# A change to a kernel

A Trainium2 kernel in raw Bass. Each change is traced through the code before it is run; then its result is given, and at the end why.

## The inputs

From the reference program:

~~~python
kernel_name = 'mk_adaln_ffn_d1_seqx_r4_66b874'
~~~

The reference program's inputs, by name, type and shape:

~~~text
x: float32 [4, 512, 512]
cond_2048: float32 [4, 512]
L0_cond_W_emb: float32 [512, 1024]
L0_cond_b_emb: float32 [1024]
L0_cond_g_norm: float32 [512]
L0_cond_W_qkv: float32 [512, 1536]
L0_cond_g_q: float32 [32]
L0_cond_g_k: float32 [32]
L0_cond_W_out: float32 [512, 512]
L0_ffn_ln1_w: float32 [512]
L0_ffn_ln2_w: float32 [512]
L0_ffn_kv_d_w: float32 [512, 128]
L0_ffn_q_d_w: float32 [512, 128]
L0_ffn_k_u_w: float32 [128, 256]
L0_ffn_v_u_w: float32 [128, 512]
L0_ffn_q_u_w: float32 [128, 256]
L0_ffn_rope_k_w: float32 [512, 256]
L0_ffn_rope_q_w: float32 [128, 256]
L0_ffn_o_w: float32 [512, 512]
L0_ffn_sh_gate: float32 [512, 256]
L0_ffn_sh_up: float32 [512, 256]
L0_ffn_sh_down: float32 [256, 512]
L0_ffn_r_gate: float32 [7, 512, 256]
L0_ffn_r_up: float32 [7, 512, 256]
L0_ffn_r_down: float32 [7, 256, 512]
L0_ffn_router_w: float32 [512, 7]
L0_ffn_router_b: float32 [7]
~~~

## The kernel

This version passes the check below. Parts that the changes do not touch are left out, as marked.

~~~python
from contextlib import ExitStack
import math
import numpy as np
import concourse.bass as bass
from concourse import mybir
F32 = mybir.dt.float32
F32R = mybir.dt.float32r
I32 = mybir.dt.int32
ALU = mybir.AluOpType
ACT = mybir.ActivationFunctionType
AX = mybir.AxisListType
P = 128
B, S, D = 4, 512, 512
NT, NC = S // P, D // P
H, DH = 16, 32
RD = DH // 2
# ... lines 17 to 20 left out
HPG, NG = P // DH, H * DH // P
# ... lines 22 to 29 left out
NPR = H // 2
HALF = P // 2
# ... lines 32 to 45 left out
def before_heads(j):
    keys = [key for part in normalize(j) for key in part] + [("x", j, c) for c in range(NC)]
    square, norm, scale = normalize(j + 1)
    for n in range(2 * NT):
        keys += [("qk", j, n)] + ([("hsum", j, n - 1)] if n else [])
        keys += {2: square, 5: norm, 6: scale}.get(n, [])
# ... lines 52 to 57 stand in the diff
    i, j, after, at = k - 1, k + 1, k + 2, {}
    def put(steps, keys):
        for m, key in zip(steps, keys):
            at.setdefault(m, []).append(key)
    each = lambda kind, b, n: [(kind, b, x) for x in range(n)]
    turns = lambda b, g: [("turn", b, g, c) for c in "kq"]
# ... lines 64 to 92 left out
    if j < NB and phase(j) == 1:
# ... lines 94 to 96 left out
        put((26, 30, 33, 39) if k == B - 2 else (39, 47, 55, 59), each("v", j, NT))
        for g in range(NG):
            late = 3 if k == 0 and g == 0 else 0
            put((28, 29) if g == 0 and k else (33, 34) if g == 0 else (30 + 8 * g, 31 + 8 * g), hscales(j, g))
# ... lines 101 to 111 stand in the diff
            put((40, 41, 42, 43) if k == 0 else (24, 25, 28, 29), square)
            put((44, 45, 46, 47), norm)
            put((51, 52, 53, 54), scale)
# ... lines 115 to 127 left out
    if k == NB - 1:
        put((56,), [("upto", k)])
        put(range(50, 50 + NC + NI), [("ws", n) for n in range(NC + NI)])
    return at
# ... lines 132 to 137 stand in the diff
    if engine == "ACT":
# ... lines 139 to 145 stand in the diff
        for m in range(STEPS_H):
            for key in BESIDE[k].get(m, ()):
                at.setdefault(k * STEPS_H + m + later(engine, key), []).append(key)
    assert max(at) < NSTEPS
    return at
LAG_VALUE, LAG_LO, LAG_W2 = 1, 1, -2
# ... lines 152 to 174 left out
for M_ in range(NSTEPS):
    IN_ORDER += [("max", max_turn(M_))] if max_turn(M_) else []
    IN_ORDER += BESIDE[M_ // STEPS_H].get(M_ % STEPS_H, [])
# ... lines 178 to 186 stand in the diff
NROUTED = (2 * B * S - NR) // P + NR
NTILES = NSHARED + NROUTED
# ... lines 189 to 196 left out
SMALL_AT, TILES_AT, TILES_SIZE = 1152, 8160, 24576
WEIGHTS_AT, SBUF_END = TILES_AT + TILES_SIZE, 229344
class Ring:
    def __init__(self, name, sem, banks, no=None):
        self.banks, self.n, self.no = banks, len(banks), no
        self.full = [sem(f"{name}_full{i}") for i in range(self.n)]
        self.free = [sem(f"{name}_free{i}") for i in range(self.n)]
    def item(self, m):
        return self.no[m] if self.no else m
    def bank(self, m):
        return self.banks[self.item(m) % self.n]
    def wait_free(self, eng, m):
        m = self.item(m)
        if m >= self.n:
            eng.wait_ge(self.free[m % self.n], m // self.n)
    def wait_full(self, eng, m):
        m = self.item(m)
        eng.wait_ge(self.full[m % self.n], m // self.n + 1)
    def wait_read(self, eng, m):
        m = self.item(m)
        eng.wait_ge(self.free[m % self.n], m // self.n + 1)
    def filled(self, ins, m):
        ins.then_inc(self.full[self.item(m) % self.n], 1)
    def cleared(self, ins, m):
        ins.then_inc(self.free[self.item(m) % self.n], 1)
def build(nc, x_d, cond_d, wemb_d, bemb_d, gnorm_d, wqkv_d, gq_d, gk_d, wout_d, ln1_d, ln2_d, kvd_d,
          qd_d, ku_d, vu_d, qu_d, rk_d, rq_d, ow_d, gate_d, up_d, down_d, rw_d, rb_d, cos_d, sin_d,
          out_d):
    dram = lambda name, shape: nc.dram_tensor(name, shape, F32, kind="Internal").ap()
    x1_s = dram("x1_s", (B, P, NT, D))
    acc_s = dram("acc_s", (B * S + SPARE, D))
# ... lines 228 to 234 stand in the diff
        psum = ctx.enter_context(nc.psum_tensor("psum", [P, 8, 512], F32))
        at = lambda name, where, shape, dt=F32: nc.alloc_sbuf_tensor_at(name, shape, dt, offset=where)
        class Strip:
            def __init__(self, where):
                self.where = where
            def __call__(self, name, shape, dt=F32):
                t = at(name, self.where, shape, dt)
                self.where += -(-math.prod(shape[1:]) * 4 // 32) * 32
                return t
# ... lines 244 to 261 left out
        assert small.where <= TILES_AT
        heads_ = Strip(TILES_AT)
# ... lines 264 to 269 stand in the diff
        hth, htl = tiles("tile_h_hi", [P, 2, NI, P], F32R), tiles("tile_h_lo", [P, 2, NI, P], F32R)
        sg, hv = tiles("tile_gate", [P, 2, INNER]), tiles("tile_h", [P, 2, INNER])
        yb = tiles("tile_y", [P, 2, D])
        assert tiles.where == TILES_AT + TILES_SIZE
        first = Strip(WEIGHTS_AT)
        w1h, w1l = first("w1_hi", [P, NC, 3 * D], F32R), first("w1_lo", [P, NC, 3 * D], F32R)
        w1_raw = at("w1_raw", first.where - 4 * NC * 3 * D, [P, NC, 3 * D])
        o1h, o1l = first("wout_hi", [P, NC, D], F32R), first("wout_lo", [P, NC, D], F32R)
        o1_raw = at("wout_raw", first.where - 4 * NC * D, [P, NC, D])
        second = Strip(WEIGHTS_AT)
# ... lines 280 to 286 stand in the diff
        ln2row = second("ln2_row", [P, D])
        assert second.where <= first.where
        rest = Strip(first.where)
        split = rest("split", [P, 4, S], F32R)
        probs = rest("probs", [P, NX, S])
        vals = [rest(f"vals{n}", [P, NT, H, VW]) for n in range(2)]
        vs = rest("vs", [P, 2, S])
# ... lines 294 to 297 left out
        ev = rest("o_pair", [P, S])
        mrow = rest("max_rows", [P, P], F32R)
        yt = rest("yt", [P, NT, D])
# ... lines 301 to 310 stand in the diff
        erh, erl = last_("routed_hi", [P, NR, NC + NI, 512], F32R), last_("routed_lo", [P, NR, NC + NI, 512], F32R)
        ew_size = 4 * (NC + NI) * 512
        er_lo_at = last_.where - NR * ew_size
# ... lines 314 to 321 left out
        work.where = last_.where - ew_size * 2 * NR + 4 * 2 * NT * P
# ... lines 323 to 331 left out
        part = work("part", [P, 2, 2, B * NT])
        ones = work("ones", [P, P])
        upto, tok1 = work("upto", [P, P]), work("token_plus_1", [P, B * NT])
# ... lines 335 to 338 left out
        v_ld, v2_ld = sem("vectors_loaded"), sem("small_tables_loaded")
# ... lines 340 to 349 left out
        o2_ld, o2_hi, o2_lo = (sem(f"wo_{x}") for x in ("loaded", "hi_ready", "lo_ready"))
        x_ld, x_sq, x_n = sem("x_loaded"), sem("x_squares"), sem("x_normalized")
# ... lines 352 to 361 stand in the diff
        sums_ld, heads_mv = [sem(f"prob_sums_loaded{i}") for i in range(2)], sem("odd_pair_moved")
        inv_ok, inv_st, inv_ld = sem("sums_inverted"), sem("inverse_sums_stored"), sem("inverse_sums_loaded")
# ... lines 364 to 367 left out
        ring = Ring("ring", sem, (0, 1), RING_NO)
# ... lines 369 to 374 left out
        xg_ld, y_st = ([sem(f"tile_{x}{i}") for i in range(2)] for x in ("rows_loaded", "stored"))
        xg_got, y_added = ([sem(f"tile_{x}{i}") for i in range(2)] for x in ("rows_gathered", "added"))
        t_mm, x_hi, x_lo = (sem(f"tile_{x}") for x in ("turned", "x_hi", "x_lo"))
# ... lines 378 to 404 left out
        W2_D, W2_KU, W2_Q, W2_VU = 0, 2048, 2304, 2816
        W2_LOADS = {41: (0, 1), 44: (2,), 49: (3, 4), 52: (5, 6)}
        W2_CUT = [(n * 512, 512) for n in range(6)] + [(3072, 256)]
        def wait_stack(eng, p):
            eng.wait_ge(stack_ld[p % 4], 96 * (p // 4 + (1 if p % 4 else 2)))
# ... lines 410 to 412 left out
        def _(sp):
            def split_no(j, g):
# ... lines 415 to 438 stand in the diff
            def place_first(c):
                for role in FIRST_PARTS[c]:
                    sp.dma_start(stack[DH * role:DH * role + DH, FIRST_SIDE[c], 0, :].bitcast(F32),
                                 split[0:DH, FIRST_PARTS[c][role], :].bitcast(F32)).then_inc(stack_ld[0], 16)
            def place_rows(p):
                ring.wait_read(sp, ("max", p))
                at_ = p % 4 * 2
                sp.dma_start(stack[XSTACK:XSTACK + 1, 0, at_:at_ + 2, :].bitcast(F32).rearrange("a h (t c) -> a (h t) c", c=P),
                             mrow[DH * (p % 2):DH * (p % 2) + 2 * NT, :].bitcast(F32)).then_inc(rows_ld[p % 2], 16)
            def take_sums(k, p):
                n = NPR * k + p
                o.wait_read(sp, n)
                src = ev if p % 2 else raw[:, p // 2 % 2, :]
                for side in range(2):
                    row = HALF * side + DH
                    to = HALF * side + DH * (p % 2)
                    sp.dma_start(rden[to:to + DH, :], src[row:row + 1, :]).then_inc(sums_ld[p % 2], 16)
                if p % 2:
                    sp.wait_ge(sums_ld[0], 32 * (n // 2 + 1))
                    for side in range(2):
                        to = HALF * side + DH
                        sp.dma_start(raw[to:to + DH, p // 2 % 2, :],
                                     ev[HALF * side:HALF * side + DH, :]).then_inc(heads_mv, 16)
            def store_inverse(k, c):
                sp.wait_ge(inv_ok, NC * k + c + 1)
                sp.dma_start(inv_s.rearrange("h (d n) -> (h d) n", d=DH), rden[:, :]).then_inc(inv_st, 16)
            def load_inverse(k, c):
# ... lines 466 to 468 left out
                sp.dma_start(inv[:, :], inv_s.unsqueeze(1).broadcast_to([HPG, DH, S])).then_inc(inv_ld, 16)
            def load_x(j):
                if j:
                    ring.wait_full(sp, ("x", j - 1, NC - 1))
                if j < B:
                    src = x_d[j].rearrange("(t p) n -> p t n", p=P)
                else:
                    src = x1_s[j - B]
# ... lines 477 to 482 left out
            def load_x1(i):
                if i > B:
                    ring.wait_full(sp, ("x2", i - 1, NC - 1))
# ... lines 486 to 507 left out
            for row, rows, src in ((16, 8, bemb_d), (24, 4, gnorm_d), (28, 4, ln1_d)):
                sp.dma_start(vrow[row:row + rows, :], src.rearrange("(c p) -> c p", p=P)).then_inc(v_ld, 16)
            for row, src in ((32, gq_d), (33, gk_d)):
                sp.dma_start(vrow[row:row + 1, :].rearrange("a (h d) -> a h d", d=DH),
                             src.rearrange("(a d) -> a d", a=1).unsqueeze(1).broadcast_to([1, HPG, DH])).then_inc(v_ld, 16)
            load_x(0)
            for n in range(2):
                sp.dma_start(wemb[:, 2 * n:2 * n + 2, :],
# ... lines 516 to 523 stand in the diff
            sp.wait_ge(c_ok, CONSTANTS)
            for t_ in (acc_s, acc2_s, x2_s):
                sp.dma_start(t_[B * S:, :], oh[:, 0, :].bitcast(F32)).then_inc(spare_set, 16)
# ... lines 527 to 538 left out
            for k in range(NB):
                i, j = k - 1, k + 1
                for m in range(STEPS_H):
# ... lines 542 to 547 left out
                            store_inverse(*key[1:])
                        elif key[0] == "inverse_in":
                            load_inverse(*key[1:])
# ... lines 551 to 556 stand in the diff
                    if i >= B and m == 20:
                        load_y(i)
                    if B <= k < LAST and m == 61:
# ... lines 560 to 568 left out
                    if k == B - 2 and m in W2_LOADS:
                        if m == min(W2_LOADS):
                            ring.wait_full(sp, ("v", B - 1, NT - 1))
                        for n in W2_LOADS[m]:
                            to, width, src = w2_parts[n]
                            if to < W2_KU:
                                out = w2_raw[:, 0:W2_KU].rearrange("p (c n) -> p c n", c=NC)[:, :, to:to + width]
                                sp.dma_start(out, src.rearrange("(c p) n -> p c n", p=P)).then_inc(w2_ld, 16)
                            else:
                                sp.dma_start(w2_raw[:, to:to + width], src).then_inc(w2_ld, 16)
                    if k == B and m == 54:
                        ring.wait_full(sp, ("out", B - 1, NT - 1))
                        sp.dma_start(o2_raw[:, :, :], ow_d.rearrange("(c p) n -> p c n", p=P)).then_inc(o2_ld, 16)
                        sp.dma_start(ln2row[:, :], ln2_d.rearrange("(a n) -> a n", a=1).broadcast_to([P, D])).then_inc(o2_ld, 16)
# ... lines 583 to 645 left out
        def _(pe):
            def three(out, lhs, rhs, ready=None):
                n = len(lhs)
                for i, ((ah, al), (bh, bl)) in enumerate(zip(lhs, rhs)):
                    if ready:
                        ready(i)
                    nc.tensor.matmul(out, ah, bh, start=(i == 0), stop=False)
                    nc.tensor.matmul(out, al, bh, start=False, stop=False)
                    last = nc.tensor.matmul(out, ah, bl, start=False, stop=(i == n - 1))
                return last
            def turn(key, src):
# ... lines 657 to 660 left out
            def product(key, lhs, rhs, ready=None):
                ring.wait_free(pe, key)
                n = rhs[0][0].shape[-1]
                ring.filled(three(psum[:, ring.bank(key), 0:n], lhs, rhs, ready), key)
            def first_chunk_ready(c):
                pe.wait_ge(v_lo, VALUE_NO["x", 0, c] + 1)
                pe.wait_ge(w1_lo, c + 1)
            def chans():
                return [(xh[:, c, :], xl[:, c, :]) for c in range(NC)]
            def tokens(t):
                return [(xh[:, c, t * P:(t + 1) * P], xl[:, c, t * P:(t + 1) * P]) for c in range(NC)]
            def o_tokens(t):
                return [(oh[:, c, t * P:(t + 1) * P], ol[:, c, t * P:(t + 1) * P]) for c in range(NC)]
            def w1(at_, n):
                return [(w1h[:, c, at_:at_ + n], w1l[:, c, at_:at_ + n]) for c in range(NC)]
            def w2(at_, n):
# ... lines 677 to 684 stand in the diff
                    c, = at_
                    if c == 0:
                        pe.wait_ge(x_n, NT * (j + 1))
                    turn(key, lambda t: xt[:, t, c * P:(c + 1) * P])
                elif kind == "kv_d":
# ... lines 690 to 693 left out
                    product(key, w2d(0, P), chans())
                elif kind == "q_d":
# ... lines 696 to 726 stand in the diff
                    p, = at_
                    o.wait_read(pe, NPR * j + p)
# ... lines 729 to 734 left out
                elif kind == "turn_o":
                    c, = at_
                    for p in (2 * c, 2 * c + 1):
                        ring.wait_read(pe, ("back", j, p))
                    turn(key, lambda t: oc[:, t, :])
                elif kind == "out":
                    t, = at_
                    if t == 0:
                        pe.wait_ge(o_lo, sum(b <= j for b, c in DIVIDED))
                        if j == LAST:
                            ring.wait_read(pe, ("turn_o", j, NC - 1))
# ... lines 746 to 756 left out
                elif kind == "upto":
                    pe.wait_ge(ones_ok, 1)
                    ring.wait_free(pe, key)
                    bank = ring.bank(key)
# ... lines 761 to 792 left out
            def scores_t(M):
# ... lines 794 to 800 left out
                bank = sk.bank(M)
# ... lines 802 to 967 left out
        def _(act):
            def copy(out, src):
                return nc.scalar.activation(out, src, ACT.Copy)
            def bank_of(key):
                ring.wait_full(act, key)
                return psum[:, ring.bank(key), :]
            def hi_of(key, out):
                copy(out, bank_of(key)).then_inc(hi_ok, 1)
            def hi_of_value(key, out):
                n = VALUE_NO[key]
                act.wait_ge(v_ok, n + 1)
                copy(out, vs[:, n % 2, :]).then_inc(v_hi, 1)
            def beside(key):
                kind, j, *at_ = key
                if kind == "square":
                    t, = at_
                    if t == 0:
# ... lines 985 to 988 left out
                    act.wait_ge(lg_ok, before(key, "router") // 2)
# ... lines 990 to 1009 left out
                elif kind == "kv_d":
                    hi_of(key, kqh[:, 0, :])
                elif kind == "q_d":
                    hi_of(key, kqh[:, 1, :])
# ... lines 1014 to 1029 stand in the diff
                        act.wait_ge(pv_mm, STEPS_H * (j - 1))
                    ring.cleared(copy(vals[j % 2][:, t, :, 0:DH], bank_of(key).rearrange("p (h d) -> p h d", d=DH)), key)
                elif kind == "turn":
# ... lines 1033 to 1035 left out
                    if NG * j + g:
                        act.wait_ge({"k": k_st, "q": q_st}[c], 16 * (NG * j + g))
# ... lines 1038 to 1041 left out
                elif kind == "o_split":
# ... lines 1043 to 1048 left out
                    copy(oh[:, c, :], raw[:, c % 2, :]).then_inc(o_hi, 1)
# ... lines 1050 to 1052 left out
            def place_first(c):
                for role in FIRST_PARTS[c]:
                    act.dma_start(stack[DH * role:DH * role + DH, FIRST_SIDE[c], 1, :].bitcast(F32),
                                  split[2 * DH:3 * DH, FIRST_PARTS[c][role], :].bitcast(F32)).then_inc(stack_ld[0], 16)
# ... lines 1057 to 1059 left out
            def pair_out(p):
                act.wait_ge(pv_mm, STEPS_P * (p + 1))
                if p % 2:
                    act.wait_ge(sums_ld[1], 32 * (p // 2))
                    act.wait_ge(heads_mv, 32 * (p // 2))
                    to = ev
                else:
                    if p >= 4:
                        act.wait_ge(o_lo, p // 2 - 1)
                    to = raw[:, p // 2 % 2, :]
# ... lines 1070 to 1190 left out
        def _(pool):
# ... lines 1192 to 1206 left out
            def lo_of_value(key, hi, out):
                n = VALUE_NO[key]
                pool.wait_ge(v_hi, n + 1)
                nc.gpsimd.tensor_tensor(out, vs[:, n % 2, :], hi.bitcast(F32), ALU.subtract).then_inc(v_lo, 1)
            def beside(key):
# ... lines 1212 to 1217 left out
                elif kind == "qk" and j < B:
# ... lines 1219 to 1222 left out
                    if n >= 2:
                        pool.wait_ge(hsum, n - 1)
                    if at_[0] == 0:
# ... lines 1226 to 1240 stand in the diff
                    nc.gpsimd.tensor_tensor(ol[:, c, :], raw[:, c % 2, :], oh[:, c, :].bitcast(F32),
                                            ALU.subtract).then_inc(o_lo, 1)
                elif kind == "out" and j >= B:
# ... lines 1244 to 1247 left out
                    nc.gpsimd.tensor_tensor(yt[:, t, :], yt[:, t, :], res[:, t, :], ALU.add).then_inc(acc_ok, 1)
            def weights(key):
                kind, n = key
                if kind == "wo1":
                    pool.wait_ge(o1_hi, n + 1)
                    nc.gpsimd.tensor_tensor(o1l[:, n, :], o1_raw[:, n, :], o1h[:, n, :].bitcast(F32),
                                            ALU.subtract).then_inc(o1_lo, 1)
                elif kind == "w2":
                    at_, width = W2_CUT[n]
                    pool.wait_ge(w2_hi, n + 1)
                    nc.gpsimd.tensor_tensor(w2l[:, at_:at_ + width], w2_raw[:, at_:at_ + width],
                                            w2h[:, at_:at_ + width].bitcast(F32), ALU.subtract).then_inc(w2_lo, 1)
                elif kind == "wo2":
                    pool.wait_ge(o2_hi, n + 1)
                    nc.gpsimd.tensor_tensor(o2l[:, n, :], o2_raw[:, n, :], o2h[:, n, :].bitcast(F32),
                                            ALU.subtract).then_inc(o2_lo, 1)
                else:
                    pool.wait_ge(es_hi, n + 1)
                    nc.gpsimd.tensor_tensor(esl[:, n, :], es_raw[:, n, :], esh[:, n, :].bitcast(F32),
                                            ALU.subtract).then_inc(es_lo, 1)
# ... lines 1268 to 1326 left out
        def _(dve):
# ... lines 1328 to 1350 left out
            def lo_of(key, hi, out):
                dve.wait_ge(hi_ok, HI_NO[key] + 1)
                ring.cleared(V.tensor_tensor(out, psum[:, ring.bank(key), :], hi.bitcast(F32), ALU.subtract), key)
            def value(key, s1, s2):
# ... lines 1355 to 1358 left out
                src = psum[:, ring.bank(key), :]
# ... lines 1360 to 1365 left out
            def beside(key):
# ... lines 1367 to 1372 left out
                elif kind == "scale":
                    t, = at_
                    V.tensor_scalar(xt[:, t, :], xt[:, t, :], rst[:, 0, t:t + 1], None, ALU.mult).then_inc(x_n, 1)
# ... lines 1376 to 1387 left out
                elif kind == "hsum":
# ... lines 1389 to 1392 left out
                    V.tensor_reduce(ssh[:, t, c * H:(c + 1) * H], vs[:, n % 2, :].rearrange("p (h d) -> p h d", d=DH),
                                    AX.X, ALU.add).then_inc(hsum, 1)
# ... lines 1395 to 1399 left out
                elif kind == "hscale":
                    g, c = at_
                    col = (D if c == "k" else 0) + g * P
# ... lines 1403 to 1425 stand in the diff
                        value(key, gqk[:, 0:1], None)
                    else:
# ... lines 1428 to 1437 left out
                elif kind == "divide":
# ... lines 1439 to 1441 left out
                    V.tensor_tensor(raw[:, c % 2, :], raw[:, c % 2, :], inv[:, :], ALU.mult).then_inc(o_div, 1)
                elif kind == "back":
                    p, = at_
                    ring.wait_full(dve, key)
                    src = psum[:, ring.bank(key), :].rearrange("p (t a d) -> p t a d", a=2, d=HALF)
                    r = rden[:, p % 2 * 2 * NT:(p % 2 + 1) * 2 * NT].rearrange("p (t a) -> p t a", a=2)
                    link(V.reciprocal(r, src[:, :, :, DH]))
                    to = oc.rearrange("p t (a o d) -> p t a o d", o=2, d=DH)[:, :, :, p % 2]
# ... lines 1450 to 1475 left out
                elif kind == "upto":
                    ring.wait_full(dve, key)
                    bank = ring.bank(key)
# ... lines 1479 to 1514 left out
            V.memset(psum[DH:HALF, o.banks[0], :], 0.0).then_inc(m_ok, 1)
# ... lines 1516 to 1522 left out
            for c in range(NC):
                dve.wait_ge(w1_hi, c + 1)
                V.tensor_tensor(w1l[:, c, :], w1_raw[:, c, :], w1h[:, c, :].bitcast(F32), ALU.subtract).then_inc(w1_lo, 1)
# ... lines 1526 to 1528 left out
            link(V.scalar_tensor_tensor(out=modall[:, :, 0:NC], in0=modall[:, :, 0:NC], scalar=1.0,
                                        in1=vcol[:, 24:24 + NC].unsqueeze(1).broadcast_to([P, B, NC]),
                                        op0=ALU.add, op1=ALU.mult))
            dve.wait_ge(r_ok, 2)
# ... lines 1533 to 1539 stand in the diff
                    V.tensor_tensor(rwl[:, :, :], rwt[:, :, :], rwh[:, :, :].bitcast(F32), ALU.subtract).then_inc(rw_lo, 1)
            for M in range(LEAD):
                maximum(M)
            for M in range(NSTEPS):
                if M + LEAD < NSTEPS:
                    maximum(M + LEAD)
                if M < NSTEPS:
                    k, m = divmod(M, STEPS_H)
                    for key in DVE_STEPS.get(M, ()):
                        if key[0] == "w2":
                            n = key[1]
                            if n < NC:
                                dve.wait_ge(w2_ld, 7 * 16)
                                w = w2_raw[:, n * 512:(n + 1) * 512]
                                V.tensor_scalar(w, w, vcol[:, 28 + n:29 + n], None, ALU.mult).then_inc(w2_sc, 1)
# ... lines 1555 to 1559 left out
            def lo_of_x(i):
                dve.wait_ge(x_hi, i + 1)
                V.tensor_tensor(xtl[:, i % 2].rearrange("p c t -> p (c t)"), psum[:, XB[i % 2], :],
                                xth[:, i % 2].rearrange("p c t -> p (c t)").bitcast(F32), ALU.subtract).then_inc(x_lo, 1)
            def hidden(i):
# ... lines 1565 to 1568 left out
                V.tensor_tensor(hv[:, q, :], psum[:, GB[q], INNER:], sg[:, q, :], ALU.mult).then_inc(h_v, 1)
# ... lines 1570 to 1600 left out
            def choose_second():
# ... lines 1602 to 1604 left out
                for d in (1, 2, 4, 8):
                    src, at_ = counts[at_], 2 if at_ == 1 else 1
                    glink(V.tensor_tensor(counts[at_][:, 8:, :], src[:, 8:, :], src[:, 8 - d:8 - d + B * NT, :], ALU.add))
                assert glink.n == STEP_COUNTED
            def weigh_and_place():
# ... lines 1610 to 1622 left out
                for d in (1, 2, 4):
                    src, at_ = ends[at_], 2 if at_ == 1 else 1
# ... lines 1625 to 1745 left out
            for b in range(B):
                dve.wait_ge(sum_ld[b], 16)
                for t in range(NT):
                    V.tensor_tensor(sum1[:, b, t, :], sum1[:, b, t, :], sum2[:, b, t, :], ALU.add).then_inc(summed, 1)
_INS = ['x', 'cond_2048', 'L0_cond_W_emb', 'L0_cond_b_emb', 'L0_cond_g_norm', 'L0_cond_W_qkv', 'L0_cond_g_q',
        'L0_cond_g_k', 'L0_cond_W_out', 'L0_ffn_ln1_w', 'L0_ffn_ln2_w', 'L0_ffn_kv_d_w', 'L0_ffn_q_d_w',
        'L0_ffn_k_u_w', 'L0_ffn_v_u_w', 'L0_ffn_q_u_w', 'L0_ffn_rope_k_w', 'L0_ffn_rope_q_w', 'L0_ffn_o_w',
        'gate', 'up', 'down', 'L0_ffn_router_w', 'L0_ffn_router_b', 'rope_cos', 'rope_sin']
def rope_tables():
# ... lines 1755 to 1762 stand in the diff
    data = dict(inputs)
    for name in ("gate", "up", "down"):
        shared = np.asarray(inputs[f"L0_ffn_sh_{name}"])[None]
        data[name] = np.concatenate([shared, np.asarray(inputs[f"L0_ffn_r_{name}"])], axis=0)
    data["rope_cos"], data["rope_sin"] = rope_tables()
    nc = bacc.Bacc("TRN2", target_bir_lowering=False, num_devices=1,
                   dynamic_dma_scratch_size=1024)
    arrays, args = {}, []
    for name in _INS:
        a = np.ascontiguousarray(data[name])
# ... lines 1773 to 1778 left out
~~~

## The check

Each version is built for the chip and then run in the instruction-level simulator with its race detector on. The run must end, and the outputs must be finite and agree with the reference within bounds. A version can fail by a data race, a semaphore race, a deadlock, NaN or inf, wrong values, a read of memory that it has not written, or a refusal by the build. The simulator fills memory that was never written with NaN and refuses most reads of bytes that still belong to an earlier tile.

## Change 1, to the kernel above

~~~diff
--- before.py
+++ after.py
@@ -52,6 +52,8 @@
     keys += [("hsum", j, 2 * NT - 1)] + [("hnorm", j, n) for n in range(4)] + [("hscale", j, 0, c) for c in "kq"]
     keys += [("v", j, t) for t in range(NT - 1)] + [("turn", j, 0, c) for c in "qk"] + [("v", j, NT - 1)]
     return keys + [("hscale", j, 1, c) for c in "kq"] + [("turn", j, 1, c) for c in "qk"]
+PARTS = (("k", 0), ("k", 1), ("k", 2), ("k", 3), ("q", 0), ("q", 1), ("q", 2), ("q", 3))
+PART_STEPS, ROT_STEPS, V_STEPS = (6, 8, 10, 12, 15, 17, 18, 20), (14, 23), (26, 35, 38, 42)
 def by_turns(k, p):
     return k == NB - 1 and p >= NPR - 2
 def beside_heads(k):
@@ -101,11 +103,9 @@
             put((32 + 8 * g + late, 34 + 8 * g + late), turns(j, g))
     elif j < NB:
         put((1, 4), [("kv_d", j), ("q_d", j)])
-        for n in range(2 * NT):
-            put((6 + 2 * n, 7 + 2 * n), [("qk", j, n), ("rope", j, n)])
-        put((23, 27, 35, 39), each("v", j, NT))
-        for g, m in enumerate(((30, 32), (37, 40), (45, 48), (55, 56))):
-            put(m, turns(j, g))
+        put(PART_STEPS, each("part", j, len(PARTS)))
+        put(ROT_STEPS, [("rot", j, c) for c in "kq"])
+        put(V_STEPS, each("v", j, NT))
     if after < NB:
         square, norm, scale = normalize(after)
         if phase(j) == 1:
@@ -132,6 +132,8 @@
 FIRST = before_heads(0)
 BESIDE = [beside_heads(k) for k in range(NB)]
 LAST = NB - 1
+def is_plain(key):
+    return key[0] == "part" and PARTS[key[2]][1] < 2
 def is_value(key):
     return key[0] in ("x", "turn") and key[1] < B and key[-1] != "k"
 def later(engine, key):
@@ -139,7 +141,7 @@
         return LAG_VALUE if is_value(key) else 0
     if key[0] == "w2":
         return LAG_W2
-    return LAG_LO if key[0] in ("x", "turn", "kv_d", "q_d", "x2") and not is_value(key) else 0
+    return LAG_LO if is_plain(key) or key[0] in ("x", "turn", "kv_d", "q_d", "x2") and not is_value(key) else 0
 def steps_of(engine):
     at = {}
     for k in range(NB):
@@ -178,9 +180,9 @@
 IN_ORDER += AFTER
 def numbered(kinds):
     return {key: n for n, key in enumerate(x for x in IN_ORDER if kinds(x))}
-RING_NO = numbered(lambda x: x[0] in ("max", "x", "qk", "v", "turn", "kv_d", "q_d", "back", "turn_o", "out", "x2", "router", "upto"))
+RING_NO = numbered(lambda x: x[0] in ("max", "x", "qk", "part", "v", "turn", "kv_d", "q_d", "back", "turn_o", "out", "x2", "router", "upto"))
 VALUE_NO = numbered(is_value)
-HI_NO = numbered(lambda x: x[0] in ("kv_d", "q_d", "turn_o", "x2") or x[0] in ("x", "turn") and x not in VALUE_NO)
+HI_NO = numbered(lambda x: is_plain(x) or x[0] in ("kv_d", "q_d", "turn_o", "x2") or x[0] in ("x", "turn") and x not in VALUE_NO)
 DIVIDED = [(k, c) for k in range(NB) for c in range(NC) if not by_turns(k, 2 * c)]
 NV = len(VALUE_NO)
 NSHARED = B * NT
@@ -228,7 +230,7 @@
     acc2_s = dram("acc2_s", (B * S + SPARE, D))
     x2_s = dram("x2_s", (B * S + SPARE, D))
     by_batch = lambda t: t[0:B * S].rearrange("(b t p) n -> b p t n", t=NT, p=P)
-    split_s = dram("split_s", (NG, P, 4, S))
+    split_s = dram("split_s", (2, NG, P, 4, S))
     inv_s = dram("inverse_s", (HPG, S))
     with ExitStack() as ctx:
         sem = lambda name: ctx.enter_context(nc.semaphore(name))
@@ -264,6 +266,9 @@
         qk = heads_("qk", [P, NT, 2 * D])
         xt = heads_("xt", [P, NT, D])
         assert heads_.where == TILES_AT + TILES_SIZE
+        turned = Strip(TILES_AT)
+        rope, terms = turned("rope", [P, 2, S]), turned("rope_terms", [P, 4, S])
+        assert turned.where <= TILES_AT + 4 * NT * 2 * D
         tiles = Strip(TILES_AT)
         xg = tiles("tile_rows", [P, 2, D])
         xth, xtl = tiles("tile_x_hi", [P, 2, NC, P], F32R), tiles("tile_x_lo", [P, 2, NC, P], F32R)
@@ -280,7 +285,6 @@
         w2h, w2l = second("w2_hi", [P, 3328], F32R), second("w2_lo", [P, 3328], F32R)
         w2_raw = at("w2_raw", second.where - 4 * 3328, [P, 3328])
         kqh, kql = second("kq_hi", [P, 2, S], F32R), second("kq_lo", [P, 2, S], F32R)
-        rp = second("rope_in", [P, 2, H * RD])
         o2h, o2l = second("wo_hi", [P, NC, D], F32R), second("wo_lo", [P, NC, D], F32R)
         o2_raw = at("wo_raw", second.where - 4 * NC * D, [P, NC, D])
         res = second("res", [P, NT, D])
@@ -301,10 +305,9 @@
         xh, xl = rest("xh", [P, NC, S], F32R), rest("xl", [P, NC, S], F32R)
         junk = rest("junk", [P, S])
         ssh = rest("ssh", [P, NT, 2 * H])
-        rope = rest("rope", [P, 2, NT, RD])
         rwt = yt[:, 0, 0:NC * NE].rearrange("p (c e) -> p c e", e=NE)
         vrow = junk[:, 0:P]
-        wemb = at("w_emb", rest.where - 4 * (2 * NT * RD + NT * 2 * H + S + 2 * NC * S), [P, NC, 2 * D])
+        wemb = at("w_emb", rest.where - 4 * (NT * 2 * H + S + 2 * NC * S), [P, NC, 2 * D])
         last_ = Strip(WEIGHTS_AT)
         esh, esl = last_("shared_hi", [P, NC + NI, 512], F32R), last_("shared_lo", [P, NC + NI, 512], F32R)
         es_raw = at("shared_raw", WEIGHTS_AT + 4 * (NC + NI) * 512, [P, NC + NI, 512])
@@ -352,10 +355,11 @@
         h_sq, h_n = sem("h_squares"), sem("h_normalized")
         hi_ok = sem("hi_of_psum")
         v_ok, v_hi, v_lo = sem("value_ready"), sem("value_hi"), sem("value_lo")
-        qk_ok = sem("qk_copied")
         hsq, hsum = sem("head_squares"), sem("head_square_sums")
         h_sc = sem("heads_scaled")
-        rot_in, rot, rot_add = sem("rotary_inputs"), sem("rotary_terms"), sem("rotary_added")
+        rope_ld, rot, rot_add = sem("rope_tables_loaded"), sem("rotary_terms"), sem("rotary_added")
+        rot_hi, rot_lo = sem("rotated_hi"), sem("rotated_lo")
+        part_st = [sem(f"parts_stored{i}") for i in range(2)]
         k_st, q_st = sem("split_k_stored"), sem("split_q_stored")
         stack_ld, rows_ld = [sem(f"stack_loaded{i}") for i in range(4)], [sem(f"max_rows_loaded{i}") for i in range(2)]
         pv_mm = sem("pv_products")
@@ -415,24 +419,39 @@
                 return NG * j + g + 1
             def store_k(j, g):
                 ring.wait_read(sp, ("turn", j, g, "k"))
-                if j:
+                if j >= 2:
                     for a in range(2):
-                        wait_stack(sp, NPR * (j - 1) + 2 * g + a)
-                sp.dma_start(split_s[g][:, 2:4], split[:, 2:4, :].bitcast(F32)).then_inc(k_st, 16)
+                        wait_stack(sp, NPR * (j - 2) + 2 * g + a)
+                sp.dma_start(split_s[j % 2, g][:, 2:4], split[:, 2:4, :].bitcast(F32)).then_inc(k_st, 16)
             def store_q(j, g):
-                if j < B:
-                    sp.wait_ge(v_lo, VALUE_NO["turn", j, g, "q"] + 1)
+                sp.wait_ge(v_lo, VALUE_NO["turn", j, g, "q"] + 1)
+                sp.dma_start(split_s[j % 2, g][:, 0:2], split[:, 0:2, :].bitcast(F32)).then_inc(q_st, 16)
+            def store_part(j, n):
+                c, a = PARTS[n]
+                if n == 0:
+                    for p in range(NPR):
+                        wait_stack(sp, NPR * (j - 2) + p)
+                if a < 2:
+                    ring.wait_read(sp, ("part", j, n))
                 else:
-                    ring.wait_read(sp, ("turn", j, g, "q"))
-                sp.dma_start(split_s[g][:, 0:2], split[:, 0:2, :].bitcast(F32)).then_inc(q_st, 16)
+                    sp.wait_ge(rot_lo, 4 * (j - B) + 2 * "kq".index(c) + a - 1)
+                heads, rows = ((slice(8 * a, 8 * a + 8), slice(0, RD)) if a < 2 else
+                               (slice(0, H), slice(RD + RD // 2 * (a - 2), RD + RD // 2 * (a - 1))))
+                to = split_s[j % 2].rearrange("g (h p) c t -> (g h) p c t", p=DH)
+                role = 2 * "qk".index(c)
+                sp.dma_start(to[heads, rows, role:role + 2, :],
+                             split[:, n % 2 * 2:n % 2 * 2 + 2, :].bitcast(F32)).then_inc(part_st[n % 2], 16)
             def load_pair(k, q):
                 p = NPR * k + q
                 if p >= 4:
                     sk.wait_full(sp, STEPS_P * (p - 4) + STEPS_P - 1)
-                src = split_s[q // 2].rearrange("(h p) c t -> p c h t", p=DH)
+                src = split_s[k % 2, q // 2].rearrange("(h p) c t -> p c h t", p=DH)
                 heads, at_ = slice(q % 2, HPG, 2), p % 4 * 2
                 for n, (stored, parts) in enumerate(((k_st, (2, 2, 3)), (q_st, (0, 1, 0)))):
-                    sp.wait_ge(stored, 16 * split_no(k, q // 2))
+                    if k < B:
+                        sp.wait_ge(stored, 16 * split_no(k, q // 2))
+                    else:
+                        sp.wait_ge(part_st[n], 16 * len(PARTS) // 2 * (k - B + 1))
                     for role, c in enumerate(parts):
                         sp.dma_start(stack[DH * role:DH * role + DH, 1 - n, at_:at_ + 2, :].bitcast(F32),
                                      src[:, c, heads, :]).then_inc(stack_ld[p % 4], 16)
@@ -516,8 +535,6 @@
                              wemb_d.rearrange("(k p) n -> p k n", p=P)[:, 2 * n:2 * n + 2]).then_inc(wemb_ld, 16)
             for c in range(NC):
                 sp.dma_start(w1_raw[:, c, :], wqkv_d[c * P:(c + 1) * P, :]).then_inc(w1_ld[c // 2], 16)
-            sp.dma_start(rope[:, 0], cos_d.rearrange("(t p) r -> p t r", p=P)).then_inc(v2_ld, 16)
-            sp.dma_start(rope[:, 1], sin_d.rearrange("(t p) r -> p t r", p=P)).then_inc(v2_ld, 16)
             sp.dma_start(rwt[:, :, 0:NR], rw_d.rearrange("(c p) e -> p c e", p=P)).then_inc(v2_ld, 16)
             sp.dma_start(rb[:, 0:NR], rb_d.rearrange("(a e) -> a e", a=1).broadcast_to([P, NR])).then_inc(v2_ld, 16)
             sp.dma_start(o1_raw[:, :, :], wout_d.rearrange("(c p) n -> p c n", p=P)).then_inc(o1_ld, 16)
@@ -551,6 +568,17 @@
                     for key in BESIDE[k].get(m - 2, ()):
                         if key[0] == "turn":
                             {"k": store_k, "q": store_q}[key[3]](*key[1:3])
+                        if is_plain(key):
+                            store_part(*key[1:])
+                    for key in BESIDE[k].get(m - 4, ()):
+                        if key[0] == "rot":
+                            for n, part in enumerate(PARTS):
+                                if part[0] == key[2] and part[1] >= 2:
+                                    store_part(key[1], n)
+                    if k == B - 1 and m == 2:
+                        ring.wait_full(sp, ("turn", B - 1, NG - 1, "q"))
+                        for n, src in enumerate((cos_d, sin_d)):
+                            sp.dma_start(rope[:, n, :], src).then_inc(rope_ld, 16)
                     for next_, q in loads_at(m):
                         if k + next_ < NB and (k or m):
                             load_pair(k + next_, q)
@@ -677,8 +705,10 @@
                 return w2h[:, at_:at_ + n], w2l[:, at_:at_ + n]
             def w2d(at_, n):
                 return [w2(W2_D + c * 512 + at_, n) for c in range(NC)]
-            def latent(n, t):
-                return kqh[:, n, t * P:(t + 1) * P], kql[:, n, t * P:(t + 1) * P]
+            def latent(n, at_):
+                return kqh[:, n, at_], kql[:, n, at_]
+            def rotary(at_, half):
+                return [w[:, at_:at_ + H * RD].rearrange("p (h a d) -> p a h d", h=H, a=2)[:, half] for w in (w2h, w2l)]
             def beside(key):
                 kind, j, *at_ = key
                 if kind == "x":
@@ -696,31 +726,29 @@
                     product(key, w2d(P, P), chans())
                 elif kind == "qk":
                     t, c = divmod(at_[0], 2)
-                    if j < B:
-                        if at_[0] == 0 and j:
-                            pe.wait_ge(v_lo, VALUE_NO["x", j, NC - 1] + 1)
-                        product(key, tokens(t), w1(c * D, D), None if at_[0] or j else first_chunk_ready)
-                    elif c == 0:
-                        if t == 0:
-                            for x in ("kv_d", "q_d"):
-                                ring.wait_read(pe, (x, j))
-                        product(key, [latent(1, t)], [w2(W2_Q, 512)])
+                    if at_[0] == 0 and j:
+                        pe.wait_ge(v_lo, VALUE_NO["x", j, NC - 1] + 1)
+                    product(key, tokens(t), w1(c * D, D), None if at_[0] or j else first_chunk_ready)
+                elif kind == "part":
+                    if at_[0] == 0:
+                        for x in ("kv_d", "q_d"):
+                            ring.wait_read(pe, (x, j))
+                    c, a = PARTS[at_[0]]
+                    if a < 2:
+                        product(key, [w2((W2_KU if c == "k" else W2_Q) + a * P, P)], [latent("kq".index(c), slice(0, S))])
+                    elif c == "k":
+                        product(key, [rotary(W2_D + n * 512 + 256, a - 2) for n in range(NC)], chans())
                     else:
-                        ring.wait_free(pe, key)
-                        three(psum[:, ring.bank(key), 0:256], [latent(0, t)], [w2(W2_KU, 256)])
-                        ring.filled(three(psum[:, ring.bank(key), 256:512], tokens(t), w2d(256, 256)), key)
+                        product(key, [rotary(W2_Q + 256, a - 2)], [latent(1, slice(0, S))])
                 elif kind == "v":
                     t, = at_
                     if j < B:
                         product(key, tokens(t), w1(2 * D, D))
                     else:
-                        product(key, [latent(0, t)], [w2(W2_VU, 512)])
+                        product(key, [latent(0, slice(t * P, t * P + P))], [w2(W2_VU, 512)])
                 elif kind == "turn":
                     g, c = at_
-                    if j < B:
-                        pe.wait_ge(h_sc, 2 * NG * j + 2 * g + (1 if c == "k" else 2))
-                    elif g == 0 and c == "k":
-                        pe.wait_ge(rot_add, 2 * NT * (j - B + 1))
+                    pe.wait_ge(h_sc, 2 * NG * j + 2 * g + (1 if c == "k" else 2))
                     col = (D if c == "k" else 0) + g * P
                     turn(key, lambda t: qk[:, t, col:col + P])
                 elif kind == "back":
@@ -977,6 +1005,13 @@
                 n = VALUE_NO[key]
                 act.wait_ge(v_ok, n + 1)
                 copy(out, vs[:, n % 2, :]).then_inc(v_hi, 1)
+            def split_free(j, n):
+                if j == B:
+                    for stored in (k_st, q_st):
+                        act.wait_ge(stored, 16 * NG * B)
+                stores = len(PARTS) // 2 * (j - B) + n // 2
+                if stores:
+                    act.wait_ge(part_st[n % 2], 16 * stores)
             def beside(key):
                 kind, j, *at_ = key
                 if kind == "square":
@@ -1014,16 +1049,18 @@
                 elif kind == "qk":
                     n, = at_
                     t, c = divmod(n, 2)
-                    if j < B:
-                        ring.cleared(copy(qk[:, t, c * D:(c + 1) * D], bank_of(key)), key)
-                    else:
-                        bank = bank_of(key)
-                        copy(qk[:, t, c * D:(c + 1) * D].rearrange("p (h d) -> p h d", d=DH)[:, :, 0:RD],
-                             bank[:, 0:H * RD].rearrange("p (h d) -> p h d", d=RD)).then_inc(qk_ok, 1)
-                        n += 2 * NT * (j - B)
-                        if n >= 2:
-                            act.wait_ge(rot, n - 1)
-                        ring.cleared(copy(rp[:, c, :], bank[:, H * RD:]), key)
+                    ring.cleared(copy(qk[:, t, c * D:(c + 1) * D], bank_of(key)), key)
+                elif kind == "part":
+                    if is_plain(key):
+                        split_free(j, at_[0])
+                        hi_of(key, split[:, at_[0] % 2 * 2, :])
+                elif kind == "rot":
+                    c, = at_
+                    for a in range(2):
+                        n = PARTS.index((c, 2 + a))
+                        split_free(j, n)
+                        act.wait_ge(rot_add, 4 * (j - B) + 2 * "kq".index(c) + a + 1)
+                        copy(split[:, n % 2 * 2, :], terms[:, 2 * a, :]).then_inc(rot_hi, 1)
                 elif kind == "v":
                     t, = at_
                     if j >= 2:
@@ -1226,15 +1263,18 @@
                         pool.wait_ge(v_lo, sum(x in VALUE_NO for x in IN_ORDER[:IN_ORDER.index(key)]))
                     src = qk[:, t, c * D:(c + 1) * D]
                     nc.gpsimd.tensor_tensor(vs[:, n % 2, :], src, src, ALU.mult).then_inc(hsq, 1)
-                elif kind == "rope":
-                    n, = at_
-                    t, c = divmod(n, 2)
-                    n += 2 * NT * (j - B)
-                    pool.wait_ge(rot, n + 1)
-                    r = lambda a: vs[:, n % 2, a * 256:(a + 1) * 256].rearrange("p (h d) -> p h d", d=RD)
-                    nc.gpsimd.tensor_tensor(
-                        qk[:, t, c * D:(c + 1) * D].rearrange("p (h d) -> p h d", d=DH)[:, :, RD:DH],
-                        r(0), r(1), ALU.add).then_inc(rot_add, 1)
+                elif kind == "rot":
+                    c, = at_
+                    n = 4 * (j - B) + 2 * "kq".index(c)
+                    pool.wait_ge(rot, 2 * n + 4)
+                    for a, op in enumerate((ALU.subtract, ALU.add)):
+                        nc.gpsimd.tensor_tensor(terms[:, 2 * a, :], terms[:, 2 * a, :], terms[:, 2 * a + 1, :],
+                                                op).then_inc(rot_add, 1)
+                    for a in range(2):
+                        at_ = PARTS.index((c, 2 + a)) % 2 * 2
+                        pool.wait_ge(rot_hi, n + a + 1)
+                        nc.gpsimd.tensor_tensor(split[:, at_ + 1, :], terms[:, 2 * a, :], split[:, at_, :].bitcast(F32),
+                                                ALU.subtract).then_inc(rot_lo, 1)
                 elif kind == "o_split":
                     c, = at_
                     pool.wait_ge(o_hi, NC * j + c + 1)
@@ -1403,23 +1443,23 @@
                     x = qk[:, :, col:col + P].rearrange("p t (h d) -> p t h d", d=DH)
                     r = rsh[:, 0, :].rearrange("p (t x) -> p t x", t=NT)[:, :, col // DH:col // DH + HPG]
                     V.tensor_tensor(x, x, r.unsqueeze(3).broadcast_to([P, NT, HPG, DH]), ALU.mult).then_inc(h_sc, 1)
-                elif kind == "rope":
-                    n, = at_
-                    t, c = divmod(n, 2)
-                    ring.wait_read(dve, ("qk", j, n))
-                    n += 2 * NT * (j - B)
-                    if n >= 2:
-                        dve.wait_ge(rot_add, n - 1)
+                elif kind == "part":
+                    c, a = PARTS[at_[0]]
+                    if a < 2:
+                        to = at_[0] % 2 * 2
+                        lo_of(key, split[:, to, :], split[:, to + 1, :])
                     else:
-                        dve.wait_ge(v_lo, NV)
-                    x = rp[:, c, :].rearrange("p (h d) -> p h d", d=RD)
-                    t1 = vs[:, n % 2, 0:256].rearrange("p (h d) -> p h d", d=RD)
-                    t2 = vs[:, n % 2, 256:512].rearrange("p (h d) -> p h d", d=RD)
-                    wide = lambda a, w: a.unsqueeze(1).broadcast_to([P, H, w])
-                    V.tensor_tensor(t1, x, wide(rope[:, 0, t, :], RD), ALU.mult)
-                    V.tensor_tensor(t2[:, :, 0:RD // 2], x[:, :, RD // 2:RD], wide(rope[:, 1, t, 0:RD // 2], RD // 2), ALU.mult)
-                    V.tensor_tensor(t2[:, :, RD // 2:RD], x[:, :, 0:RD // 2], wide(rope[:, 1, t, RD // 2:RD], RD // 2),
-                                    ALU.mult).then_inc(rot, 1)
+                        ring.wait_full(dve, key)
+                        n = 4 * (j - B) + 2 * "kq".index(c) + a - 2
+                        if a == 2:
+                            dve.wait_ge(rot_lo, n)
+                            if j == B:
+                                dve.wait_ge(rope_ld, 32)
+                        bank = psum[:, ring.bank(key), :]
+                        V.tensor_tensor(terms[:, a * 2 - 4, :], bank, rope[:, 0, :], ALU.mult).then_inc(rot, 1)
+                        V.tensor_tensor(terms[:, 7 - 2 * a, :], bank, rope[:, 1, :], ALU.mult).then_inc(rot, 1)
+                        dve.wait_ge(rot, 2 * n + 2)
+                        dve.sem_inc(ring.free[RING_NO[key] % 2], 1)
                 elif kind == "turn":
                     g, c = at_
                     if c == "q" and j < B:
@@ -1533,7 +1573,7 @@
             for key in FIRST[3 * NT:]:
                 beside(key)
                 if key == ("hnorm", 0, 3):
-                    dve.wait_ge(v2_ld, 64)
+                    dve.wait_ge(v2_ld, 32)
                     dve.sem_inc(rw_ok, 1)
                 if key == ("turn", 0, 0, "k"):
                     dve.wait_ge(rw_hi, 1)
@@ -1755,8 +1795,7 @@
     half = RD // 2
     freq = (1.0 / np.float32(10000.0) ** (np.arange(0, RD, 2, dtype=np.float32) / np.float32(RD))).astype(np.float32)
     ang = np.outer(np.arange(S, dtype=np.float32), freq).astype(np.float32)
-    cos, sin = np.cos(ang), np.sin(ang)
-    return (np.concatenate([cos, cos], 1).astype(np.float32), np.concatenate([-sin, sin], 1).astype(np.float32))
+    return tuple(np.tile(f(ang).T, (H, 1)).astype(np.float32) for f in (np.cos, np.sin))
 def kernel(**inputs):
     import concourse.bacc as bacc
     from concourse.bass_utils import run_bass_kernel_spmd as run
~~~

### Trace

1. Inventory, in diff order.
- Schedule: `PARTS`, `PART_STEPS`, `ROT_STEPS`, `V_STEPS` replace the phase-2 `qk`, `rope` and `turn` keys.
- `is_plain` enters `later` and `HI_NO`; `part` enters `RING_NO`.
- DRAM `split_s` gains a leading 2.
- `rope` and `terms` overlay `TILES_AT`; `rp` and the old `rope` go; `wemb` is re-based.
- Semaphores: `qk_ok` and `rot_in` go; `rope_ld`, `rot_hi`, `rot_lo`, `part_st[2]` come.
- SP: `store_k`, `store_q`, new `store_part`, `load_pair`, the rope load, the `v2_ld` loads.
- PE: `rotary`, `part`, `v`, `turn`.
- ACT: `split_free`, `part`, `rot`. Pool: `rot`. DVE: `part`, and the `v2_ld` wait of 32.
- Host: the tables become 128 rows by 512.

2. Overlay space. `rope` is 2*512*4 = 4096 bytes and `terms` 8192, together 12288. The bound is 4*4*2*512 = 16384, the size of `qk`. With `xt` at 8192, the two fill `TILES_SIZE` = 24576, so `qk` begins at `TILES_AT`. The assertion holds. `wemb` loses 2*NT*RD words in its offset exactly as `rest` loses the old `rope`, so it still starts at `xh`.

3. Does the rope load overwrite `qk` while it is still read? It is issued at k = 3, m = 2, after `ring.wait_full(sp, ("turn", B - 1, NG - 1, "q"))`. That turn belongs to BESIDE[2], step 58, and is the last read of `qk`. The Trainium skill says matmuls complete in program order, so the earlier turns are finished too. The scaling and squares precede those turns through `h_sc`. Later phase-2 keys no longer write `qk`. DVE waits `rope_ld` for 32, two loads of 16. This place closes.

4. `v2_ld`: two rope loads were removed from four printed ones, leaving the router weight and bias loads, 2*16 = 32. The new wait of 32 agrees.

5. `split_s` addressing. Viewed as `(g h) p c t`, it has 16 heads of 32 rows. Plain part a covers heads 8a to 8a+7, rows 0 to 15: 128 rows. Part a = 2 covers rows 16 to 23 and a = 3 rows 24 to 31 of all 16 heads: 128 each. Roles are 0 for q and 2 for k, two planes each. The SBUF source steps partitions only in dim 0, and the multi-dim side is DRAM. Every byte is covered by eight stores, four on each `part_st`, matching `16 * len(PARTS) // 2 * (k - B + 1)` = 64 for k = 4.

6. Rotary arithmetic. Part 2 (x1) fills `terms[0]` with x1*cos and `terms[3]` with x1*sin; part 3 (x2) fills `terms[2]` with x2*cos and `terms[1]` with x2*sin. Pool makes `terms[0] - terms[1]` and `terms[2] + terms[3]`. That is the rotation. Pool waits `rot` for 2n + 4: for k at j = 4, n = 0, this is 4, after four DVE products. For q, n = 4 and the wait is 12; the preceding `rot` total is 4 per pair of parts, so 8 after q, not 12. Recount: `n = 4 * (j - B) + 2 * "kq".index(c)` gives 2 for q, so the wait is 8. It agrees.

7. Slots in `split`. Part n uses planes `n % 2 * 2` and the next one. Part 4 therefore shares its slot with parts 0 and 2. `split_free(j, n)` guards this: `stores = len(PARTS) // 2 * (j - B) + n // 2`, then `act.wait_ge(part_st[n % 2], 16 * stores)`. By hand for j = 4: n = 0 waits for none, n = 2 for 16, n = 4 for 32, n = 6 for 48. On `part_st[0]`, 32 needs the stores of parts 0 and 2 both finished.

8. When does SP issue those stores? A plain part is stored at `BESIDE[k].get(m - 2)`, a rotated one at `BESIDE[k].get(m - 4)` of its `rot` key. From `PART_STEPS` = 6, 8, 10, 12, 15, 17, 18, 20 and `ROT_STEPS` = 14, 23:
- parts 0 and 1: SP steps 8 and 10;
- part 4 (q, 0), step 15: SP step 17;
- `rot` k, step 14, hence parts 2 and 3: SP step 18;
- part 5, step 17: SP step 19.
So SP takes part 4 before parts 2 and 3.

9. Can SP pass part 4 without its data? `store_part(4, 4)` has a = 0 and executes `ring.wait_read(sp, ("part", j, n))` before its DMA. That wait needs the `free` increment of this ring item. It comes from DVE's `lo_of`, by `ring.cleared`, after `dve.wait_ge(hi_ok, HI_NO[key] + 1)`. The `hi_ok` increment is ACT's `hi_of(key, split[:, 0, :])`, placed after `split_free(4, 4)`, which waits for `part_st[0]` >= 32.

10. Could some other increment satisfy a link of this chain? `part_st[0]` is incremented only in `store_part`; at SP step 17 it stands at 16, from part 0. Part 2's store follows at step 18 on the same SP stream. `free` of that bank reaches the needed count only when item part 4 is cleared, since the next item in the bank needs PE's `wait_free` on it. `hi_ok` is counted in ACT's order, and ACT stands at part 4. The `rot` k key at ACT step 14 is already past: it waits `part_st[0]` for 16 and `part_st[1]` for 16, both met. Its completed planes simply wait for SP.

11. The cycle is SP (part 4 read) on DVE (hi of part 4) on ACT (`part_st[0]` at 32) on SP (store of part 2). All four links are printed and independent of timing. It occurs at k = 3, the first block preparing j = B. Left-out SP lines between could only add waits for other keys; the printed calls to `store_part` are at m - 2 and m - 4.

12. Remaining places. `store_k` and `store_q` alternate halves and `store_k` waits for pairs of j - 2; `store_q` follows it on SP, but its own waits name only `v_lo`. DVE's `dve.sem_inc` on `free` follows a wait on its products' `rot`, so completion is covered. The `rotary` weight operand is 16 by 8 elements from one partition row, SBUF, F32R, 128 columns in all. Neither outranks the cycle. The waits guarding the tile buffers against late `terms` reads are left out.

13. Weighing: the address, arithmetic and counter changes mostly agree, but the store order on SP contradicts the slot reuse that ACT waits for. This stops every schedule at part 4 of the first phase-2 batch, before any output is complete. The forecast is a deadlock.

Verdict before the run: it deadlocks (chance of passing: 4 in 100).

### Result

The version was refused by the build.

~~~text
AssertionError: matmul: the stationary operand (lhsT) lowers to [[3328, 128], [16, 16], [1, 8]], which must be a [K, M] pattern with exactly one free dimension (got 3 dims including the partition dim); slice or rearrange lhsT so its free dims merge (the compiler back end: "RHS AP can only have one free dimension")
  line 880, in _: beside(key)
  line 740, in beside: product(key, [rotary(W2_D + n * 512 + 256, a - 2) for n in range(NC)], chans())
  line 692, in product: ring.filled(three(psum[:, ring.bank(key), 0:n], lhs, rhs, ready), key)
  line 680, in three: nc.tensor.matmul(out, ah, bh, start=(i == 0), stop=False)
~~~

## Trying a fix

The message names `rotary`: `lhsT` lowers to partitions `[3328, 128]`, then `[16, 16]` and `[1, 8]`. The view `(h a d)` takes 8 of each head's 16 columns, so the gaps never merge into one free dimension; step 12 let it pass. The change's `rotary` line set this off. 128 adjacent columns for each half are enough; ordering both rotary weights by half on the host, where tables and weights are already prepared, leaves the device loads and `w2_ld` counts alone. Hidden behind it is the cycle of steps 7 to 11: part 4 waits for part 2's store, which SP issues one step later. Rotated parts therefore get own planes: the unused 16384 - 12288 = 4096 bytes of the overlay, and `vs`, which the removed rope code used. Parts 4 and 5 then await only one earlier store.

~~~diff
--- before.py
+++ after.py
@@ -269,4 +269,5 @@
         turned = Strip(TILES_AT)
         rope, terms = turned("rope", [P, 2, S]), turned("rope_terms", [P, 4, S])
+        turned_split = turned("rotated_split", [P, 2, S], F32R)
         assert turned.where <= TILES_AT + 4 * NT * 2 * D
         tiles = Strip(TILES_AT)
@@ -296,4 +297,9 @@
         vals = [rest(f"vals{n}", [P, NT, H, VW]) for n in range(2)]
         vs = rest("vs", [P, 2, S])
+        vs_split = at("vs_split", rest.where - 4 * 2 * S, [P, 2, S], F32R)
+        def part_at(n):
+            if PARTS[n][1] < 2:
+                return split[:, n % 2 * 2:n % 2 * 2 + 2, :]
+            return (turned_split, vs_split)[n % 2][:, :, :]
         stack = rest("stack", [P, 2, NSTK, S], F32R)
         oh, ol = rest("o_hi", [P, NC, S], F32R), rest("o_lo", [P, NC, S], F32R)
@@ -441,5 +447,5 @@
                 role = 2 * "qk".index(c)
                 sp.dma_start(to[heads, rows, role:role + 2, :],
-                             split[:, n % 2 * 2:n % 2 * 2 + 2, :].bitcast(F32)).then_inc(part_st[n % 2], 16)
+                             part_at(n).bitcast(F32)).then_inc(part_st[n % 2], 16)
             def load_pair(k, q):
                 p = NPR * k + q
@@ -709,5 +715,5 @@
                 return kqh[:, n, at_], kql[:, n, at_]
             def rotary(at_, half):
-                return [w[:, at_:at_ + H * RD].rearrange("p (h a d) -> p a h d", h=H, a=2)[:, half] for w in (w2h, w2l)]
+                return w2(at_ + half * P, P)
             def beside(key):
                 kind, j, *at_ = key
@@ -1010,5 +1016,5 @@
                     for stored in (k_st, q_st):
                         act.wait_ge(stored, 16 * NG * B)
-                stores = len(PARTS) // 2 * (j - B) + n // 2
+                stores = len(PARTS) // 2 * (j - B) + (0, 1, 1, 3)[n // 2]
                 if stores:
                     act.wait_ge(part_st[n % 2], 16 * stores)
@@ -1061,5 +1067,5 @@
                         split_free(j, n)
                         act.wait_ge(rot_add, 4 * (j - B) + 2 * "kq".index(c) + a + 1)
-                        copy(split[:, n % 2 * 2, :], terms[:, 2 * a, :]).then_inc(rot_hi, 1)
+                        copy(part_at(n)[:, 0, :], terms[:, 2 * a, :]).then_inc(rot_hi, 1)
                 elif kind == "v":
                     t, = at_
@@ -1272,7 +1278,7 @@
                                                 op).then_inc(rot_add, 1)
                     for a in range(2):
-                        at_ = PARTS.index((c, 2 + a)) % 2 * 2
+                        to = part_at(PARTS.index((c, 2 + a)))
                         pool.wait_ge(rot_hi, n + a + 1)
-                        nc.gpsimd.tensor_tensor(split[:, at_ + 1, :], terms[:, 2 * a, :], split[:, at_, :].bitcast(F32),
+                        nc.gpsimd.tensor_tensor(to[:, 1, :], terms[:, 2 * a, :], to[:, 0, :].bitcast(F32),
                                                 ALU.subtract).then_inc(rot_lo, 1)
                 elif kind == "o_split":
@@ -1805,4 +1811,7 @@
         data[name] = np.concatenate([shared, np.asarray(inputs[f"L0_ffn_r_{name}"])], axis=0)
     data["rope_cos"], data["rope_sin"] = rope_tables()
+    for name in ("L0_ffn_rope_k_w", "L0_ffn_rope_q_w"):
+        w = np.asarray(inputs[name])
+        data[name] = w.reshape(-1, H, 2, RD // 2).transpose(0, 2, 1, 3).reshape(w.shape)
     nc = bacc.Bacc("TRN2", target_bir_lowering=False, num_devices=1,
                    dynamic_dma_scratch_size=1024)
~~~

The stationary slices become 128 adjacent columns, in the head and channel order of the tables and stores. The overlay ends exactly at its 16384-byte bound. Part 4 waits for 16, part 6 for 48; part 3's extra increment is ordered after part 1's, so part 5's wait does not race. The risks are a left-out reader of `vs` in these blocks, and ring or tile waits not printed, since the original change never reached the simulator. Chance of passing: 62 in 100.

The patched version read memory that it had not written, or went out of bounds.

~~~text
RuntimeError: Attempt to read data for sbuf tensor wo_hi_95 (id: 52) accessed memory that's potentially conflicting with
  - upto_156 (line 238, 
~~~

### A second try, on top of the first

The first fault is gone and the run no longer stops at part 4; another fault, hidden behind both, now shows. The message is cut after `line 238, `. It says that a read of `wo_hi` meets bytes that belong to `upto`. The change deleted `rp`, 2 * 256 * 4 = 2048 bytes, from `second`, so `o2h` slid from offset 2 * 13312 + 2 * 4096 + 2048 = 36864 to 34816. `work`, which holds `ones` and `upto`, keeps its place. The key `("upto", k)` belongs to the last block, where `o2h` still serves; in the kernel above the idle `rp` likely lay under `upto`. The repair restores the offsets of `o2h`, `o2l`, `res` and `ln2row`. Reserving 2048 bytes does so without an `rp`; moving `work` would rest on left-out lines.

~~~diff
--- before.py
+++ after.py
@@ -287,4 +287,5 @@
         w2_raw = at("w2_raw", second.where - 4 * 3328, [P, 3328])
         kqh, kql = second("kq_hi", [P, 2, S], F32R), second("kq_lo", [P, 2, S], F32R)
+        second.where += 4 * 2 * H * RD
         o2h, o2l = second("wo_hi", [P, NC, D], F32R), second("wo_lo", [P, NC, D], F32R)
         o2_raw = at("wo_raw", second.where - 4 * NC * D, [P, NC, D])
~~~

`wo_hi` starts at 36864 again, as in the version that passes, and `second` ends at 63488, below the 65536 of `first`, so the assertion holds. `o2_raw` is placed relative to `second.where` and follows. `rest` lost only its last tensor, so nothing else there moved. What remains is the end of the kernel, which the stopped run may not have reached: tile buffers over `terms` and the rotated planes, and the values themselves. Chance of passing: 83 in 100.

The patched version passed the check.

The pass confirms that restoring the 2048 bytes keeps `upto` off `o2h`; the patched version was not run on a chip. The patch cures the refusal and the overlap; `second` leaves those bytes without a tensor of its own. "no longer stops at part 4" is false: the build refused first, so no run had stopped there, and the separate planes were not tested alone. That `rp` lay under `upto`, marked likely, rested on left-out lines; the two runs fit it, since `upto` met `o2h` with `o2h` at 34816 and not with it at 36864.

## Why change 1 failed

The build's rule decides: outside DoubleRow, the stationary operand as lowered, its free dims merged where they can, is [K, M] with exactly one free dimension. `three` passes `lhs` to `nc.tensor.matmul` as that operand. Before the change the rotary weights stood on the right of the product, in `w2d(256, 256)` and `[w2(W2_Q, 512)]`, one contiguous run each.

The run of the first patch showed a second fault: in a strip whose `where` is not set anew in between, removing one tensor moves every later one, and live tensors of different strips may not share bytes. `rp` had kept `o2h` clear of `upto`.

On a chip. The build refuses this version, so no program exists and nothing reaches a chip.

The trace in hindsight. Step 12 met the deciding operand and let it go: "The `rotary` weight operand is 16 by 8 elements from one partition row". It checked memory, dtype and the total of 128 columns, and assumed that the total was enough. Its "Neither outranks the cycle" was false, and so was the forecast of step 13: the build refused the operand before any schedule could run.

Step 2 recounted the overlay and `wemb`, but not `second`, where the removal of `rp`, listed in step 1, moved `o2h`, `o2l`, `res` and `ln2row` down by 2048 bytes. Its assertion only bounds the end of the strip, so a shift downward goes unseen.

Steps 8 to 11 describe another fault, a deadlock that was not run because the build stopped first. Its chain holds in the printed code. In the patched version rotated parts have planes of their own, and part 4 waits for only 16 on `part_st[0]` at j = B. The first wait of 12 in step 6 was a slip that the same step corrected.

To carry over. For each stationary operand that a change makes or alters, write out the lowered [step, count] pairs of the view passed to the matmul, and check that the free dimensions merge into one; the element total does not show this. When a change removes, adds or resizes a tensor in a strip, recount the offsets of all that follow against what overlays them.
